# Gated cross-attention, feed-forward, and slot-routed expert layers over eight batches

A Trainium2 kernel in Tile, and a series of changes to it. Each change is traced through the code, then its result is given.

The kernel keeps all tokens in the resident SBUF tile `xall` and works through five scopes that open and close their own SBUF and PSUM pools. The first scope runs multi-query cross-attention per batch and head, and the second adds a gated feed-forward branch computed from the re-read input. The third scope pools tokens into 128 slot rows `o`. The expert scope then streams weight pieces through a five-slot ring and accumulates each group of four experts in the PSUM tile `yq` before adding it to `o`. The last scope attends from tokens back to the slots and stores the result. TensorE does the matmuls and transposes, VectorE, ScalarE and GpSimd do the rest of the arithmetic, and the framework orders them by tracking each tile's writers, readers and slots.

## The inputs

The reference program's inputs, by name, type and shape:

~~~text
x: float32 [8, 512, 512]
ctx_1024: float32 [8, 512, 512]
mask_BxS2_ik0: int32 [8, 512]
g_xattn: float32 [1]
g_ffn: float32 [1]
L0_xattn_gamma: float32 [512]
L0_xattn_ctx_gamma: float32 [512]
L0_xattn_Wq: float32 [512, 1024]
L0_xattn_Wkv: float32 [512, 128]
L0_xattn_Wout: float32 [1024, 512]
L0_xattn_Wff1: float32 [512, 4096]
L0_xattn_Wff2: float32 [2048, 512]
L0_ffn_slot_query: float32 [1, 16, 512]
L0_ffn_d_Wq: float32 [512, 512]
L0_ffn_d_Wk: float32 [512, 512]
L0_ffn_d_Wv: float32 [512, 512]
L0_ffn_d_Wo: float32 [512, 512]
L0_ffn_d_bq: float32 [512]
L0_ffn_d_bk: float32 [512]
L0_ffn_d_bv: float32 [512]
L0_ffn_d_bo: float32 [512]
L0_ffn_c_Wq: float32 [512, 512]
L0_ffn_c_Wk: float32 [512, 512]
L0_ffn_c_Wv: float32 [512, 512]
L0_ffn_c_Wo: float32 [512, 512]
L0_ffn_c_bq: float32 [512]
L0_ffn_c_bk: float32 [512]
L0_ffn_c_bv: float32 [512]
L0_ffn_c_bo: float32 [512]
L0_ffn_e_ln_g: float32 [16, 512]
L0_ffn_e_ln_b: float32 [16, 512]
L0_ffn_e_W1: float32 [16, 512, 2048]
L0_ffn_e_b1: float32 [16, 2048]
L0_ffn_e_Wg: float32 [16, 512, 2048]
L0_ffn_e_bg: float32 [16, 2048]
L0_ffn_e_W2: float32 [16, 2048, 512]
L0_ffn_e_b2: float32 [16, 512]
~~~

## The kernel

This version passes the check below.

~~~python
import math
from contextlib import ExitStack
import concourse.bass as bass
import concourse.tile as tile
from concourse import mybir
from concourse.masks import make_identity
from concourse._compat import with_exitstack
F32 = mybir.dt.float32
I32 = mybir.dt.int32
AF = mybir.ActivationFunctionType
ALU = mybir.AluOpType
AX = mybir.AxisListType
PSUM = bass.MemoryType.PSUM
P = 128
B, N, D = 8, 512, 512
NT = N // P
ND = D // P
XH, XD = 16, 64
XSCALE = XD ** -0.5
NHP = XH * XD // P
FF = 2048
NFC = FF // P
FH, FD = 16, 32
FSCALE = 1.0 / math.sqrt(FD)
NS = 16
NE = 16
EPS = 1e-5
MASKED = -1e38
LARGE = 3e38
@with_exitstack
def flamingo_block(
    ctx: ExitStack,
    tc: tile.TileContext,
    x, context, mask, g_xattn, g_ffn,
    gamma, ctx_gamma, Wq, Wkv, Wout, Wff1, Wff2,
    slot_query, d_Wq, d_Wk, d_Wv, d_Wo, d_bq, d_bk, d_bv, d_bo,
    c_Wq, c_Wk, c_Wv, c_Wo, c_bq, c_bk, c_bv, c_bo,
    e_ln_g, e_ln_b, e_W1, e_b1, e_Wg, e_bg, e_W2, e_b2,
    out,
):
    nc = tc.nc
    def rows(w):
        return w.rearrange("(c p) f -> p c f", p=P)
    const = ctx.enter_context(tc.tile_pool(name="const", bufs=1))
    resident = ctx.enter_context(tc.tile_pool(name="resident", bufs=1))
    xall = resident.tile([P, B, NT, D], F32, name="xall")
    def load_tokens(b):
        nc.sync.dma_start(xall[:, b], x[b].rearrange("(t p) d -> p t d", p=P))
    load_tokens(0)
    ident = const.tile([P, P], F32, name="ident")
    make_identity(nc, ident)
    neg_half = const.tile([P, B * NT], F32, name="neg_half")
    nc.gpsimd.memset(neg_half, -0.5)
    ones = const.tile([1, P], F32, name="ones")
    nc.gpsimd.memset(ones, 1.0)
    gates = const.tile([P, 2], F32, name="gates")
    nc.gpsimd.dma_start(gates[:, 0:1], g_xattn.partition_broadcast(P))
    nc.gpsimd.dma_start(gates[:, 1:2], g_ffn.partition_broadcast(P))
    nc.scalar.activation(gates, gates, AF.Tanh)
    tg_x, tg_f = gates[:, 0:1], gates[:, 1:2]
    vectors = [gamma, ctx_gamma, d_bq, d_bk, d_bv, c_bq, c_bk, c_bv]
    vec_rows = const.tile([4 * len(vectors), P], F32, name="vec_rows")
    for i, v in enumerate(vectors):
        nc.gpsimd.dma_start(vec_rows[4 * i : 4 * i + 4, :], v.rearrange("(g p) -> g p", p=P))
    vec = const.tile([P, 4 * len(vectors)], F32, name="vec")
    gammaT, ctx_gammaT, dbqT, dbkT, dbvT, cbqT, cbkT, cbvT = (
        vec[:, 4 * i : 4 * i + 4] for i in range(len(vectors))
    )
    mv1 = const.tile([P, B * NT, 2], F32, name="mv1")
    rs1 = const.tile([P, B * NT], F32, name="rs1")
    mv2 = const.tile([P, B * NT, 2], F32, name="mv2")
    rs2 = const.tile([P, B * NT], F32, name="rs2")
    mvy = const.tile([P, B * NT, 2], F32, name="mvy")
    rsy = const.tile([P, B * NT], F32, name="rsy")
    qt = const.tile([P, ND, FH * NS], F32, name="qt")
    bk_rows = const.tile([P, 2], F32, name="bk_rows")
    def col(t, k, n=1):
        return t[:, k : k + n]
    def stats(pool, srcs, mv, rs):
        n = len(srcs)
        st = pool.tile([P, NT, 6], F32, tag="bn", name="bn")
        for i, s in enumerate(srcs):
            nc.vector.bn_stats(st[:, i, :], s)
            nc.vector.bn_aggr(mv[:, i, :], st[:, i, :])
        ve = pool.tile([P, NT], F32, tag="ve", name="ve")
        nc.vector.tensor_scalar(ve[:, :n], mv[:, :, 1], EPS, None, ALU.add)
        nc.gpsimd.tensor_tensor(rs, ve[:, :n], neg_half[:, :n], ALU.pow)
    def normed(dst, src, mean, rstd):
        nc.vector.tensor_scalar(dst, src, mean, rstd, ALU.subtract, ALU.mult)
    def wide(v, *shape):
        for _ in shape:
            v = v.unsqueeze(len(v.shape))
        return v.to_broadcast([v.shape[0], v.shape[1], *shape])
    with ExitStack() as sa:
        aw = sa.enter_context(tc.tile_pool(name="aw", bufs=1))
        a1 = sa.enter_context(tc.tile_pool(name="a1", bufs=1))
        a2 = sa.enter_context(tc.tile_pool(name="a2", bufs=2))
        pp = sa.enter_context(tc.tile_pool(name="pp", bufs=8))
        sm = sa.enter_context(tc.tile_pool(name="sm", bufs=8))
        ps = sa.enter_context(tc.tile_pool(name="ps_a", bufs=2, space=PSUM))
        wkk = aw.tile([P, ND, 2, XD], F32, name="wkk")
        wv = aw.tile([P, ND, XD], F32, name="wv")
        wq = aw.tile([P, ND, XH * XD], F32, name="wq")
        wo = aw.tile([P, NHP, D], F32, name="wo")
        def load_context(b):
            cn = a1.tile([P, NT, D], F32, tag="cn", name=f"cn_{b}")
            nc.sync.dma_start(cn, context[b].rearrange("(t p) d -> p t d", p=P))
            mi = a1.tile([P, N], I32, tag="mi", name=f"mi_{b}")
            nc.sync.dma_start(mi, mask[b].partition_broadcast(P))
            return cn, mi
        def prep_norms(b, loaded):
            cn, mi = loaded
            k = b * NT
            mvc = sm.tile([P, NT, 2], F32, tag="mvc", name=f"mvc_{b}")
            rsc = sm.tile([P, NT], F32, tag="rsc", name=f"rsc_{b}")
            stats(sm, [cn[:, t] for t in range(NT)], mvc, rsc)
            stats(sm, [xall[:, b, t] for t in range(NT)], mv1[:, k : k + NT], rs1[:, k : k + NT])
            xn = a1.tile([P, NT, D], F32, tag="xn", name=f"xn_{b}")
            for t in range(NT):
                normed(cn[:, t], cn[:, t], mvc[:, t, 0:1], col(rsc, t))
                normed(xn[:, t], xall[:, b, t], mv1[:, k + t, 0:1], col(rs1, k + t))
            stats(sm, [xn[:, t] for t in range(NT)], mv2[:, k : k + NT], rs2[:, k : k + NT])
            for t in range(NT):
                normed(xn[:, t], xn[:, t], mv2[:, k + t, 0:1], col(rs2, k + t))
            bias = a2.tile([P, N], F32, tag="bias", name=f"bias_{b}")
            some = sm.tile([P, 1], F32, tag="some", name=f"some_{b}")
            some_r = sm.tile([P, 1], F32, tag="some_r", name=f"some_r_{b}")
            nc.vector.tensor_scalar(bias, mi, 0.0, None, ALU.not_equal, ALU.max, accum_out=some)
            nc.vector.reciprocal(some_r, some)
            nc.vector.tensor_mul(some, some, some_r)
            nc.vector.tensor_scalar(bias, bias, 1.0, -MASKED, ALU.subtract, ALU.mult)
            nc.vector.tensor_scalar(bias, bias, some, None, ALU.mult)
            return cn, xn, bias
        def transposed(dst, src, t, scale):
            tp = ps.tile([P, ND, P], F32, tag="mm", name="tp")
            for c in range(ND):
                nc.tensor.transpose(tp[:, c, :], src[:, t, c * P : (c + 1) * P], ident)
            nc.vector.tensor_tensor(dst[:, :, t * P : (t + 1) * P], tp, wide(scale, P), ALU.mult)
        def prep_kv(b, cn):
            cT = a1.tile([P, ND, N], F32, tag="cT", name=f"cT_{b}")
            for t in range(NT):
                transposed(cT, cn, t, ctx_gammaT)
            kT = a2.tile([P, N], F32, tag="kT", name=f"kT_{b}")
            kp = ps.tile([P, N], F32, tag="mm", name=f"kp_{b}")
            for c in range(ND):
                nc.tensor.matmul(
                    kp, lhsT=wkk[:, c].rearrange("p k d -> p (k d)"), rhs=cT[:, c, :],
                    start=(c == 0), stop=(c == ND - 1),
                )
            nc.scalar.copy(kT, kp)
            v = a2.tile([P, NT, XD], F32, tag="v", name=f"v_{b}")
            vp = ps.tile([P, NT, XD], F32, tag="mm", name=f"vp_{b}")
            for t in range(NT):
                for c in range(ND):
                    nc.tensor.matmul(
                        vp[:, t, :], lhsT=cT[:, c, t * P : (t + 1) * P], rhs=wv[:, c, :],
                        start=(c == 0), stop=(c == ND - 1),
                    )
            nc.scalar.copy(v, vp)
            return kT, v
        def prep_x(b, xn):
            xnT = a1.tile([P, ND, N], F32, tag="xnT", name=f"xnT_{b}")
            for t in range(NT):
                transposed(xnT, xn, t, gammaT)
            return xnT
        def queries(b, xnT):
            qT = a1.tile([P, NHP, N], F32, tag="qT", name=f"qT_{b}")
            for hp in range(NHP):
                qp = ps.tile([P, N], F32, tag="mm", name=f"qp_{b}_{hp}")
                for c in range(ND):
                    nc.tensor.matmul(
                        qp, lhsT=wq[:, c, hp * P : (hp + 1) * P], rhs=xnT[:, c, :],
                        start=(c == 0), stop=(c == ND - 1),
                    )
                if hp % 2:
                    nc.scalar.copy(qT[:, hp, :], qp)
                else:
                    nc.vector.tensor_copy(qT[:, hp, :], qp)
            return qT
        def attend(b, h, qT, kT, bias):
            probs = []
            r0 = XD * (h % 2)
            for t in range(NT):
                sp = ps.tile([P, N], F32, tag="sim", name=f"sim_{b}_{h}_{t}")
                nc.tensor.matmul(
                    sp, lhsT=qT[r0 : r0 + XD, h // 2, t * P : (t + 1) * P],
                    rhs=kT[r0 : r0 + XD, :], start=True, stop=True,
                )
                pr = pp.tile([P, N], F32, tag="pr", name=f"pr_{b}_{h}_{t}")
                nmx = sm.tile([P, 1], F32, tag="nmx", name="nmx")
                den = sm.tile([P, 1], F32, tag="den", name="den")
                nc.vector.tensor_tensor_reduce(
                    pr, sp, bias, -XSCALE, LARGE, ALU.add, ALU.min, nmx
                )
                nc.scalar.activation(pr, pr, AF.Exp, bias=nmx, scale=-1.0, accum_out=den)
                rden = sm.tile([P, 1], F32, tag="rden", name="rden")
                nc.vector.reciprocal(rden, den)
                nc.gpsimd.tensor_scalar(pr, pr, rden, None, ALU.mult)
                probs.append(pr)
            return probs
        def turn(b, h, probs):
            pT = a2.tile([P, NT, N], F32, tag="pT", name=f"pT_{b}_{h}")
            for t in range(NT):
                tp = ps.tile([P, NT, P], F32, tag="turn", name="turn")
                for j in range(NT):
                    nc.tensor.transpose(tp[:, j, :], probs[t][:, j * P : (j + 1) * P], ident)
                if t % 2:
                    nc.scalar.copy(pT[:, :, t * P : (t + 1) * P], tp)
                else:
                    nc.vector.tensor_copy(pT[:, :, t * P : (t + 1) * P], tp)
            return pT
        def weigh(b, h, pT, v, qT, av):
            r0 = XD * (h % 2)
            if h % 2 == 0:
                av = ps.tile([P, N], F32, tag="av", name=f"av_{b}_{h}")
            for j in range(NT):
                nc.tensor.matmul(
                    av[r0 : r0 + XD, :], lhsT=v[:, j, :], rhs=pT[:, j, :],
                    start=(j == 0), stop=(j == NT - 1),
                )
            if h % 2:
                nc.scalar.copy(qT[:, h // 2, :], av)
            return av
        def add_out(b, oT):
            for t in range(NT):
                op = ps.tile([P, D], F32, tag="mm", name=f"op_{b}_{t}")
                for hp in range(NHP):
                    nc.tensor.matmul(
                        op, lhsT=oT[:, hp, t * P : (t + 1) * P], rhs=wo[:, hp, :],
                        start=(hp == 0), stop=(hp == NHP - 1),
                    )
                nc.vector.scalar_tensor_tensor(
                    xall[:, b, t], op, tg_x, xall[:, b, t], ALU.mult, ALU.add
                )
        def carried_queries():
            dwq = a2.tile([P, ND, D], F32, tag="pT", name="dwq")
            dwk = a2.tile([P, ND, D], F32, tag="pT", name="dwk")
            nc.sync.dma_start(dwq, rows(d_Wq))
            nc.sync.dma_start(dwk, rows(d_Wk))
            sq = pp.tile([NS, D], F32, tag="pr", name="sq")
            nc.sync.dma_start(sq, slot_query[0])
            sqT = pp.tile([P, ND, NS], F32, tag="pr", name="sqT")
            tp = ps.tile([P, ND, NS], F32, tag="turn", name="sq_tp")
            for c in range(ND):
                nc.tensor.transpose(tp[:, c, :], sq[:, c * P : (c + 1) * P], ident[:NS, :NS])
            nc.vector.tensor_copy(sqT, tp)
            qp = ps.tile([P, 4, NS], F32, tag="turn", name="sq_qp")
            for g in range(4):
                for c in range(ND):
                    nc.tensor.matmul(
                        qp[:, g, :], lhsT=dwq[:, c, g * P : (g + 1) * P], rhs=sqT[:, c, :],
                        start=(c == 0), stop=(c == ND - 1),
                    )
            bdq = pp.tile([P, 4, 4, NS], F32, tag="pr", name="bdq")
            nc.vector.memset(bdq, 0.0)
            for r in range(4):
                s = slice(FD * r, FD * r + FD)
                nc.vector.tensor_tensor(bdq[s, :, r, :], qp[s], wide(dbqT[s], NS), ALU.add)
            wkT = [pp.tile([P, D], F32, tag="pr", name=f"wkT_{g}") for g in range(4)]
            for g in range(4):
                tp = ps.tile([P, ND, P], F32, tag="turn", name=f"wk_tp_{g}")
                for c in range(ND):
                    nc.tensor.transpose(tp[:, c, :], dwk[:, c, g * P : (g + 1) * P], ident)
                nc.scalar.copy(wkT[g], tp.rearrange("p c f -> p (c f)"))
            for c2 in range(2):
                tp = ps.tile([P, 2, FH * NS], F32, tag="turn", name=f"qt_{c2}")
                for i in range(2):
                    c = 2 * c2 + i
                    for g in range(4):
                        nc.tensor.matmul(
                            tp[:, i, g * 64 : (g + 1) * 64], lhsT=wkT[g][:, c * P : (c + 1) * P],
                            rhs=bdq[:, g].rearrange("p r s -> p (r s)"), start=True, stop=True,
                        )
                nc.vector.tensor_copy(qt[:, 2 * c2 : 2 * c2 + 2, :], tp)
            tp = ps.tile([P, 2], F32, tag="turn", name="bk_tp")
            for g in range(4):
                r0 = 64 * (g % 2)
                nc.tensor.matmul(
                    tp[r0 : r0 + 64, g // 2 : g // 2 + 1],
                    lhsT=bdq[:, g].rearrange("p r s -> p (r s)"), rhs=dbkT[:, g : g + 1],
                    start=True, stop=True,
                )
            nc.vector.tensor_copy(bk_rows, tp)
        loaded = load_context(0)
        for k in range(2):
            nc.gpsimd.dma_start(wkk[:, :, k, :], rows(Wkv[:, 0:XD]))
        nc.gpsimd.dma_start(wv, rows(Wkv[:, XD : 2 * XD]))
        nc.sync.dma_start(wq, rows(Wq))
        nc.sync.dma_start(wo, rows(Wout))
        vp = ps.tile([P, 4 * len(vectors)], F32, tag="mm", name="vec_p")
        nc.tensor.transpose(vp, vec_rows, ident[: 4 * len(vectors), : 4 * len(vectors)])
        nc.vector.tensor_copy(vec, vp)
        cn, xn, bias = prep_norms(0, loaded)
        carried_queries()
        for b in range(1, B):
            load_tokens(b)
        kT, v = prep_kv(0, cn)
        xnT = prep_x(0, xn)
        for b in range(B):
            qT = queries(b, xnT)
            nxt = None
            probs, pTs, av = {}, {}, None
            for h in range(XH + 2):
                if h < XH:
                    probs[h] = attend(b, h, qT, kT, bias)
                if 0 <= h - 1 < XH:
                    pTs[h - 1] = turn(b, h - 1, probs.pop(h - 1))
                if 0 <= h - 2 < XH:
                    av = weigh(b, h - 2, pTs.pop(h - 2), v, qT, av)
                if b + 1 < B:
                    if h == 1:
                        loaded = load_context(b + 1)
                    if h == 3:
                        ncn, nxn, nbias = prep_norms(b + 1, loaded)
                    if h == 10:
                        nxt = prep_kv(b + 1, ncn)
                    if h == 12:
                        xnT = prep_x(b + 1, nxn)
            add_out(b, qT)
            if b + 1 < B:
                (kT, v), bias = nxt, nbias
    with ExitStack() as sb:
        bw = sb.enter_context(tc.tile_pool(name="bw", bufs=1))
        b2 = sb.enter_context(tc.tile_pool(name="b2", bufs=2))
        b3 = sb.enter_context(tc.tile_pool(name="b3", bufs=3))
        ps = sb.enter_context(tc.tile_pool(name="ps_b", bufs=3, space=PSUM))
        ps1 = sb.enter_context(tc.tile_pool(name="ps_b1", bufs=1, space=PSUM))
        NW = 4
        WC = FF // NW
        w1a, w1g, w2 = [], [], []
        def prep(b):
            k = b * NT
            xnT = b2.tile([P, ND, N], F32, tag="xnT", name=f"xnTb_{b}")
            for t in range(NT):
                xt = b3.tile([P, D], F32, tag="xt", name=f"xt_{b}_{t}")
                nc.sync.dma_start(xt, x[b, t * P : (t + 1) * P, :])
                normed(xt, xt, mv1[:, k + t, 0:1], col(rs1, k + t))
                normed(xt, xt, mv2[:, k + t, 0:1], col(rs2, k + t))
                tp = ps1.tile([P, ND, P], F32, tag="tp", name=f"tpb_{b}_{t}")
                for c in range(ND):
                    nc.tensor.transpose(tp[:, c, :], xt[:, c * P : (c + 1) * P], ident)
                nc.vector.tensor_tensor(
                    xnT[:, :, t * P : (t + 1) * P], tp, wide(gammaT, P), ALU.mult
                )
                yield xnT
        def hidden(b, fc, xnT):
            k, f0 = fc // NW, (fc % NW) * P
            gp = ps.tile([P, N], F32, tag="ag", name=f"gp_{b}_{fc}")
            ap = ps.tile([P, N], F32, tag="ag", name=f"ap_{b}_{fc}")
            for dst, w in ((gp, w1g[k]), (ap, w1a[k])):
                for c in range(ND):
                    nc.tensor.matmul(
                        dst, lhsT=w[:, c, f0 : f0 + P], rhs=xnT[:, c, :],
                        start=(c == 0), stop=(c == ND - 1),
                    )
            sg = b3.tile([P, N], F32, tag="sg", name=f"sg_{b}_{fc}")
            nc.scalar.activation(sg, gp, AF.Silu)
            nc.vector.tensor_mul(sg, sg, ap)
            return sg
        def project(fc, gT, acc):
            for t in range(NT):
                nc.tensor.matmul(
                    acc[t], lhsT=gT[:, t * P : (t + 1) * P], rhs=w2[fc // NW][:, fc % NW, :],
                    start=(fc == 0), stop=(fc == NFC - 1),
                )
        preparing = prep(0)
        first = next(preparing)
        for k in range(NW):
            w1g.append(bw.tile([P, ND, WC], F32, name=f"w1g_{k}"))
            nc.sync.dma_start(w1g[k], rows(Wff1[:, FF + k * WC : FF + (k + 1) * WC]))
            w1a.append(bw.tile([P, ND, WC], F32, name=f"w1a_{k}"))
            nc.sync.dma_start(w1a[k], rows(Wff1[:, k * WC : (k + 1) * WC]))
            if k == 0:
                for _ in preparing:
                    pass
            w2.append(bw.tile([P, NW, D], F32, name=f"w2_{k}"))
            nc.sync.dma_start(w2[k], rows(Wff2[k * WC : (k + 1) * WC, :]))
        xnT = first
        behind = None
        def settle(b, fc, gT, acc):
            project(fc, gT, acc)
            if fc == NFC - 1:
                for t in range(NT):
                    nc.vector.scalar_tensor_tensor(
                        xall[:, b, t], acc[t], tg_x, xall[:, b, t], ALU.mult, ALU.add
                    )
        for b in range(B):
            acc = [
                ps1.tile([P, D], F32, tag=f"acc{t}", name=f"acc_{b}_{t}") for t in range(NT)
            ]
            nxt = None
            for fc in range(NFC):
                gT = hidden(b, fc, xnT)
                if behind is not None:
                    settle(*behind)
                behind = (b, fc, gT, acc)
                if b + 1 < B and fc >= NFC - 2 * NT and fc % 2 == 0:
                    preparing = preparing if nxt is not None else prep(b + 1)
                    nxt = next(preparing)
            xnT = nxt
        settle(*behind)
    RING = 5
    ring_scope = ExitStack()
    ring = ring_scope.enter_context(tc.tile_pool(name="ring", bufs=RING, side="right"))
    pieces = []
    for e in range(NE + 1):
        if e < NE:
            for c in range(ND):
                pieces.append(("w1", e, c))
                pieces.append(("wg", e, c))
        if e > 0:
            for q in range(4):
                pieces.append(("w2", e - 1, q))
    pieces_in = {}
    def fetch():
        if not pieces:
            return
        kind, e, i = piece = pieces.pop(0)
        t = ring.tile([P, 4, 512], F32, tag="piece", name=f"{kind}_{e}_{i}")
        if kind == "w2":
            nc.sync.dma_start(t, rows(e_W2[e, i * 512 : (i + 1) * 512, :]))
        else:
            w = e_W1 if kind == "w1" else e_Wg
            nc.sync.dma_start(t.rearrange("p q f -> p (q f)"), w[e, i * P : (i + 1) * P, :])
        pieces_in[piece] = t
    def norm_tokens(pool, b):
        y = pool.tile([P, NT, D], F32, tag="y", name=f"y_{b}")
        for t in range(NT):
            normed(y[:, t], xall[:, b, t], mvy[:, b * NT + t, 0:1], col(rsy, b * NT + t))
        return y
    def turn_tokens(pool, psum, b, y):
        yT = pool.tile([P, ND, N], F32, tag="yT", name=f"yT_{b}")
        for t in range(NT):
            tp = psum.tile([P, ND, P], F32, tag="tp", name=f"ytp_{b}_{t}")
            for c in range(ND):
                nc.tensor.transpose(tp[:, c, :], y[:, t, c * P : (c + 1) * P], ident)
            if t % 2:
                nc.scalar.copy(yT[:, :, t * P : (t + 1) * P], tp)
            else:
                nc.vector.tensor_copy(yT[:, :, t * P : (t + 1) * P], tp)
        return yT
    slots = ctx.enter_context(tc.tile_pool(name="slots", bufs=1))
    o = slots.tile([P, D], F32, name="o")
    def by_slot(a):
        return a.unsqueeze(1).to_broadcast([NS, B, D])
    with ExitStack() as sc:
        c1 = sc.enter_context(tc.tile_pool(name="c1", bufs=1))
        c2 = sc.enter_context(tc.tile_pool(name="c2", bufs=2))
        c4 = sc.enter_context(tc.tile_pool(name="c4", bufs=4))
        ps = sc.enter_context(tc.tile_pool(name="ps_c", bufs=2, space=PSUM))
        dwv = c1.tile([P, ND, D], F32, name="dwv")
        nc.sync.dma_start(dwv, rows(d_Wv))
        dwo = c1.tile([P, 4, D], F32, name="dwo")
        nc.sync.dma_start(dwo, rows(d_Wo))
        sqb = c1.tile([P, D], F32, name="sqb")
        nc.sync.dma_start(sqb, by_slot(slot_query[0]))
        dbo = c1.tile([P, D], F32, name="dbo")
        nc.sync.dma_start(dbo, d_bo.partition_broadcast(P))
        nc.gpsimd.tensor_tensor(sqb, sqb, dbo, ALU.add)
        for _ in range(RING):
            fetch()
        pooled = c1.tile([P, ND, FH, NS, B], F32, name="pooled")
        def slot_scores(b):
            k = b * NT
            stats(
                c4, [xall[:, b, t] for t in range(NT)], mvy[:, k : k + NT], rsy[:, k : k + NT]
            )
            y = norm_tokens(c2, b)
            yT = turn_tokens(c1, ps, b, y)
            probs = []
            for m in range(2):
                sp = ps.tile([P, N], F32, tag="sc", name=f"ssc_{b}_{m}")
                for c in range(ND):
                    nc.tensor.matmul(
                        sp, lhsT=qt[:, c, m * P : (m + 1) * P], rhs=yT[:, c, :],
                        start=(c == 0), stop=(c == ND - 1),
                    )
                pr = c4.tile([P, N], F32, tag="pr", name=f"spr_{b}_{m}")
                mx = c4.tile([P, 1], F32, tag="mx", name="smx")
                den = c4.tile([P, 1], F32, tag="den", name="sden")
                rden = c4.tile([P, 1], F32, tag="rden", name="srden")
                nc.vector.tensor_scalar(
                    pr, sp, bk_rows[:, m : m + 1], None, ALU.add, ALU.max, accum_out=mx
                )
                nc.vector.tensor_scalar(mx, mx, -FSCALE, None, ALU.mult)
                nc.scalar.activation(pr, pr, AF.Exp, bias=mx, scale=FSCALE, accum_out=den)
                nc.vector.reciprocal(rden, den)
                nc.gpsimd.tensor_scalar(pr, pr, rden, None, ALU.mult)
                probs.append(pr)
            return y, probs
        def slot_pool(b, y, probs):
            pT = c2.tile([P, NT, FH * NS], F32, tag="pT", name=f"spT_{b}")
            for m in range(2):
                tp = ps.tile([P, NT, P], F32, tag="tp", name=f"stp_{b}_{m}")
                for j in range(NT):
                    nc.tensor.transpose(tp[:, j, :], probs[m][:, j * P : (j + 1) * P], ident)
                nc.scalar.copy(pT[:, :, m * P : (m + 1) * P], tp)
            for half in range(2):
                pl = ps.tile([P, 2, FH, NS], F32, tag="pl", name=f"pl_{b}_{half}")
                for i in range(2):
                    c = 2 * half + i
                    for j in range(NT):
                        nc.tensor.matmul(
                            pl[:, i], lhsT=y[:, j, c * P : (c + 1) * P], rhs=pT[:, j, :],
                            start=(j == 0), stop=(j == NT - 1),
                        )
                nc.vector.tensor_copy(
                    pooled[:, 2 * half : 2 * half + 2, :, :, b].rearrange("p c h s -> p (c h) s"),
                    pl.rearrange("p c h s -> p (c h) s"),
                )
        behind = None
        for b in range(B):
            now = slot_scores(b)
            if behind is not None:
                slot_pool(*behind)
            behind = (b, *now)
        slot_pool(*behind)
        mp = ps.tile([P, 4, P], F32, tag="sc", name="mp")
        for g in range(4):
            for c in range(ND):
                for r in range(4):
                    h = 4 * g + r
                    nc.tensor.matmul(
                        mp[FD * r : FD * r + FD, g, :], lhsT=dwv[:, c, h * FD : (h + 1) * FD],
                        rhs=pooled[:, c, h].rearrange("p s b -> p (s b)"),
                        start=(c == 0), stop=(c == ND - 1),
                    )
        mT = c1.tile([P, 4, P], F32, name="mT")
        nc.vector.tensor_tensor(mT, mp, wide(dbvT, P), ALU.add)
        op = ps.tile([P, D], F32, tag="sc", name="o_p")
        for g in range(4):
            nc.tensor.matmul(
                op, lhsT=mT[:, g, :], rhs=dwo[:, g, :], start=(g == 0), stop=(g == 3)
            )
        nc.vector.tensor_add(o, op, sqb)
    cw = ctx.enter_context(tc.tile_pool(name="cw", bufs=1))
    with ExitStack() as se:
        e1 = se.enter_context(tc.tile_pool(name="e1", bufs=1))
        e2 = se.enter_context(tc.tile_pool(name="e2", bufs=2))
        ps = se.enter_context(tc.tile_pool(name="ps_e", bufs=2, space=PSUM))
        ps1 = se.enter_context(tc.tile_pool(name="ps_e1", bufs=1, space=PSUM))
        lng = e1.tile([P, D], F32, name="lng")
        nc.gpsimd.dma_start(lng, by_slot(e_ln_g))
        lnb = e1.tile([P, D], F32, name="lnb")
        nc.gpsimd.dma_start(lnb, by_slot(e_ln_b))
        b2b = e1.tile([P, D], F32, name="b2b")
        nc.gpsimd.dma_start(b2b, by_slot(e_b2))
        mvo = e1.tile([P, 1, 2], F32, name="mvo")
        rso = e1.tile([P, 1], F32, name="rso")
        stats(e1, [o], mvo, rso)
        hs = e1.tile([P, D], F32, name="hs")
        normed(hs, o, mvo[:, 0, 0:1], rso)
        nc.vector.tensor_mul(hs, hs, lng)
        nc.vector.tensor_add(hs, hs, lnb)
        nc.gpsimd.tensor_tensor(o, o, b2b, ALU.add)
        hT = e1.tile([P, ND, P], F32, name="hT")
        tp = ps1.tile([P, ND, P], F32, tag="tp", name="h_tp")
        for c in range(ND):
            nc.tensor.transpose(tp[:, c, :], hs[:, c * P : (c + 1) * P], ident)
        nc.vector.tensor_copy(hT, tp)
        held = [e1.tile([P, 4, 4, 32], F32, name=f"held_{j}") for j in range(4)]
        for j in range(4):
            nc.vector.memset(held[j], 0.0)
        def expert_in(e):
            g0 = 32 * (e // 4)
            act = []
            for nm, bvec in (("w1", e_b1), ("wg", e_bg)):
                bt = e2.tile([P, 512], F32, tag=f"b_{nm}", name=f"b_{nm}_{e}")
                nc.gpsimd.dma_start(
                    bt,
                    bvec[e].rearrange("(q f) -> q f", q=4).unsqueeze(1).to_broadcast([4, 32, 512]),
                )
                act.append((ps.tile([P, 512], F32, tag=nm, name=f"p_{nm}_{e}"), bt))
            for c in range(ND):
                for i, nm in enumerate(("w1", "wg")):
                    w = pieces_in.pop((nm, e, c))
                    for q in range(4):
                        nc.tensor.matmul(
                            act[i][0][32 * q : 32 * q + 32, :], lhsT=hT[:, c, g0 : g0 + 32],
                            rhs=w[:, q, :], start=(c == 0), stop=(c == ND - 1),
                        )
                    fetch()
            for p, bt in act:
                nc.vector.tensor_add(bt, p, bt)
                nc.scalar.activation(bt, bt, AF.Silu)
            t = act[0][1]
            nc.vector.tensor_mul(t, t, act[1][1])
            return t
        def expert_out(e, t, yq):
            j = e % 4
            if j == 0:
                yq = ps.tile([P, D], F32, tag="yq", name=f"yq_{e}")
            tp = ps1.tile([P, 4, 4, 32], F32, tag="tp", name=f"t_tp_{e}")
            for k in range(4):
                nc.tensor.transpose(
                    tp[:, k].rearrange("p q m -> p (q m)"), t[:, k * P : (k + 1) * P], ident
                )
            nc.vector.tensor_copy(held[j][:, :, :, 8 * j : 8 * j + 8], tp[:, :, :, 8 * j : 8 * j + 8])
            for q in range(4):
                w = pieces_in.pop(("w2", e, q))
                for k in range(4):
                    nc.tensor.matmul(
                        yq[32 * k : 32 * k + 32, :], lhsT=held[j][:, k, q, :], rhs=w[:, k, :],
                        start=(j == 0 and q == 0), stop=(j == 3 and q == 3),
                    )
                fetch()
            if j == 3:
                own = o[32 * (e // 4) : 32 * (e // 4) + 32, :]
                for k in range(4):
                    nc.vector.tensor_add(own, yq[32 * k : 32 * k + 32, :], own)
            return yq
        cwq, cwk, cwv, cwo = (
            cw.tile([P, ND, D], F32, name=f"cw{n}") for n in ("q", "k", "v", "o")
        )
        cbo = cw.tile([P, D], F32, name="cbo")
        yq, t = None, None
        for e in range(NE + 1):
            new = expert_in(e) if e < NE else None
            if e > 0:
                yq = expert_out(e - 1, t, yq)
            t = new
            if e == 1:
                for w, src in ((cwq, c_Wq), (cwk, c_Wk), (cwv, c_Wv), (cwo, c_Wo)):
                    nc.gpsimd.dma_start(w, rows(src))
                nc.gpsimd.dma_start(cbo, c_bo.partition_broadcast(P))
    ring_scope.close()
    with ExitStack() as sd:
        d1 = sd.enter_context(tc.tile_pool(name="d1", bufs=1))
        d2 = sd.enter_context(tc.tile_pool(name="d2", bufs=2))
        d3 = sd.enter_context(tc.tile_pool(name="d3", bufs=3))
        ps = sd.enter_context(tc.tile_pool(name="ps_d", bufs=2, space=PSUM))
        nc.vector.tensor_scalar(cbo, cbo, tg_f, None, ALU.mult)
        wqT = d1.tile([P, 4, D], F32, name="wqT")
        for g in range(4):
            tp = ps.tile([P, ND, P], F32, tag="tp", name=f"wq_tp_{g}")
            for c in range(ND):
                nc.tensor.transpose(tp[:, c, :], cwq[:, c, g * P : (g + 1) * P], ident)
            nc.scalar.copy(wqT[:, g, :], tp.rearrange("p c f -> p (c f)"))
        oT = d1.tile([P, ND, P], F32, name="oT")
        tp = ps.tile([P, ND, P], F32, tag="tp", name="o_tp")
        for c in range(ND):
            nc.tensor.transpose(tp[:, c, :], o[:, c * P : (c + 1) * P], ident)
        nc.vector.tensor_copy(oT, tp)
        spread = []
        for nm, w, bias in (("k", cwk, cbkT), ("v", cwv, cbvT)):
            kp = ps.tile([P, 4, NS, B], F32, tag="mm", name=f"{nm}_p")
            for g in range(4):
                for c in range(ND):
                    nc.tensor.matmul(
                        kp[:, g].rearrange("p s b -> p (s b)"), lhsT=w[:, c, g * P : (g + 1) * P],
                        rhs=oT[:, c, :], start=(c == 0), stop=(c == ND - 1),
                    )
            bd = d1.tile([P, 4, B, 4, NS], F32, name=f"bd_{nm}")
            nc.vector.memset(bd, 0.0)
            for r in range(4):
                s = slice(FD * r, FD * r + FD)
                for g in range(4):
                    nc.vector.tensor_scalar(
                        bd[s, g, :, r, :].rearrange("p b s -> p s b"), kp[s, g],
                        bias[s, g : g + 1], None, ALU.add,
                    )
            spread.append(bd)
        bdk, bdv = spread
        def slot_side(b):
            kt = d2.tile([P, ND, FH * NS], F32, tag="kt", name=f"kt_{b}")
            for half in range(2):
                kp = ps.tile([P, 2, FH * NS], F32, tag="mm", name=f"ktp_{b}_{half}")
                for i in range(2):
                    c = 2 * half + i
                    for g in range(4):
                        nc.tensor.matmul(
                            kp[:, i, g * 64 : (g + 1) * 64], lhsT=wqT[:, g, c * P : (c + 1) * P],
                            rhs=bdk[:, g, b].rearrange("p r s -> p (r s)"), start=True, stop=True,
                        )
                nc.scalar.copy(kt[:, 2 * half : 2 * half + 2, :], kp)
            br = d2.tile([1, FH * NS], F32, tag="br", name=f"br_{b}")
            bp = ps.tile([1, FH * NS], F32, tag="mm", name=f"br_p_{b}")
            for g in range(4):
                nc.tensor.matmul(
                    bp[:, g * 64 : (g + 1) * 64], lhsT=cbqT[:, g : g + 1],
                    rhs=bdk[:, g, b].rearrange("p r s -> p (r s)"), start=True, stop=True,
                )
            nc.vector.tensor_copy(br, bp)
            vt = d2.tile([P, 2, D], F32, tag="vt", name=f"vt_{b}")
            for m in range(2):
                vp = ps.tile([P, D], F32, tag="mm", name=f"vtp_{b}_{m}")
                for i in range(2):
                    g = 2 * m + i
                    nc.tensor.matmul(
                        vp[64 * i : 64 * i + 64, :],
                        lhsT=bdv[:, g, b].rearrange("p r s -> p (r s)"), rhs=cwo[:, g, :],
                        start=True, stop=True,
                    )
                nc.vector.tensor_copy(vt[:, m, :], vp)
            return kt, br, vt
        def token_scores(b, t, yT, kt, br):
            sp = ps.tile([P, FH, NS], F32, tag="sc", name=f"sc_{b}_{t}")
            spf = sp.rearrange("p h s -> p (h s)")
            for c in range(ND):
                nc.tensor.matmul(
                    spf, lhsT=yT[:, c, t * P : (t + 1) * P], rhs=kt[:, c, :],
                    start=(c == 0), stop=False,
                )
            nc.tensor.matmul(spf, lhsT=ones, rhs=br, start=False, stop=True)
            mx = d3.tile([P, FH], F32, tag="mx", name="mx")
            den = d3.tile([P, FH], F32, tag="den", name="den_d")
            rden = d3.tile([P, FH], F32, tag="rden", name="rden_d")
            pr = d3.tile([P, FH, NS], F32, tag="pr", name=f"pr_{b}_{t}")
            nc.vector.tensor_reduce(mx, sp, AX.X, ALU.max)
            nc.vector.tensor_tensor(pr, sp, wide(mx, NS), ALU.subtract)
            nc.scalar.activation(pr, pr, AF.Exp, scale=FSCALE)
            nc.vector.tensor_reduce(den, pr, AX.X, ALU.add)
            nc.vector.reciprocal(rden, den)
            nc.gpsimd.tensor_tensor(pr, pr, wide(rden, NS), ALU.mult)
            nc.gpsimd.tensor_tensor(xall[:, b, t], xall[:, b, t], cbo, ALU.add)
            return pr
        def token_out(b, t, pr, vt):
            prf = pr.rearrange("p h s -> p (h s)")
            tp = ps.tile([P, 2, P], F32, tag="tp", name=f"ptp_{b}_{t}")
            for m in range(2):
                nc.tensor.transpose(tp[:, m, :], prf[:, m * P : (m + 1) * P], ident)
            pT = d3.tile([P, 2, P], F32, tag="pT", name=f"pT_{b}_{t}")
            nc.scalar.copy(pT, tp)
            op = ps.tile([P, D], F32, tag="out", name=f"out_{b}_{t}")
            for m in range(2):
                nc.tensor.matmul(
                    op, lhsT=pT[:, m, :], rhs=vt[:, m, :], start=(m == 0), stop=(m == 1)
                )
            nc.vector.scalar_tensor_tensor(
                xall[:, b, t], op, tg_f, xall[:, b, t], ALU.mult, ALU.add
            )
            nc.sync.dma_start(out[b, t * P : (t + 1) * P, :], xall[:, b, t])
        y = norm_tokens(d2, 0)
        yT = turn_tokens(d2, ps, 0, y)
        kt, br, vt = slot_side(0)
        behind = []
        for b in range(B):
            for t in range(NT):
                pr = token_scores(b, t, yT, kt, br)
                behind.append((b, t, pr, vt))
                if b + 1 < B and t == 0:
                    y = norm_tokens(d2, b + 1)
                if b + 1 < B and t == 1:
                    nyT = turn_tokens(d2, ps, b + 1, y)
                if b + 1 < B and t == 2:
                    nxt = slot_side(b + 1)
                if len(behind) > 1:
                    token_out(*behind.pop(0))
            if b + 1 < B:
                yT, (kt, br, vt) = nyT, nxt
        token_out(*behind.pop(0))
_INS = [
    "x", "ctx_1024", "mask_BxS2_ik0", "g_xattn", "g_ffn",
    "L0_xattn_gamma", "L0_xattn_ctx_gamma", "L0_xattn_Wq", "L0_xattn_Wkv", "L0_xattn_Wout",
    "L0_xattn_Wff1", "L0_xattn_Wff2",
    "L0_ffn_slot_query", "L0_ffn_d_Wq", "L0_ffn_d_Wk", "L0_ffn_d_Wv", "L0_ffn_d_Wo",
    "L0_ffn_d_bq", "L0_ffn_d_bk", "L0_ffn_d_bv", "L0_ffn_d_bo",
    "L0_ffn_c_Wq", "L0_ffn_c_Wk", "L0_ffn_c_Wv", "L0_ffn_c_Wo",
    "L0_ffn_c_bq", "L0_ffn_c_bk", "L0_ffn_c_bv", "L0_ffn_c_bo",
    "L0_ffn_e_ln_g", "L0_ffn_e_ln_b", "L0_ffn_e_W1", "L0_ffn_e_b1", "L0_ffn_e_Wg",
    "L0_ffn_e_bg", "L0_ffn_e_W2", "L0_ffn_e_b2",
]
_OUTS = [((B, N, D), "float32")]
def kernel(**inputs):
    import numpy as _np
    import concourse.bacc as _bacc
    import concourse.tile as _tile
    from concourse import mybir as _mybir
    from concourse.bass_utils import run_bass_kernel_spmd as _run
    nc = _bacc.Bacc("TRN2", target_bir_lowering=False, num_devices=1)
    arrays, args = {}, []
    for name in _INS:
        a = _np.ascontiguousarray(inputs[name])
        arrays[f"in_{name}_dram"] = a
        args.append(
            nc.dram_tensor(
                f"in_{name}_dram", a.shape, _mybir.dt.from_np(a.dtype), kind="ExternalInput"
            ).ap()
        )
    for i, (shape, dtype) in enumerate(_OUTS):
        dt = _mybir.dt.from_np(_np.dtype(dtype))
        args.append(nc.dram_tensor(f"out_{i}_dram", shape, dt, kind="ExternalOutput").ap())
    with _tile.TileContext(nc) as tc:
        flamingo_block(tc, *args)
    r = _run(nc, [arrays], core_ids=[0])
    return r.results[0]["out_0_dram"]
~~~

## The check

Each version is built for the chip and then run in the instruction-level simulator with its race detector on. The run must end, and the outputs must be finite and agree with the reference within bounds. A version can fail by a data race (a PSUM bank conflict among them), a semaphore race, a deadlock, NaN or inf, wrong values, a read of memory that it has not written, or a refusal by the build. The simulator fills memory that was never written with NaN and refuses most reads of bytes that still belong to an earlier tile. Tile gives a tile its slot at its first write; tiles of one tag take their slots in the order in which the code first writes them, while other ready work may be reordered; a deadlock over slots is found when the kernel is built.

## Change 1, to the kernel above

~~~diff
--- before.py
+++ after.py
@@ -545,6 +545,10 @@
         nc.gpsimd.dma_start(lnb, by_slot(e_ln_b))
         b2b = e1.tile([P, D], F32, name="b2b")
         nc.gpsimd.dma_start(b2b, by_slot(e_b2))
+        fold = e1.tile([P, 32], F32, name="fold")
+        nc.vector.tensor_add(fold, ident[:, 0:32], ident[:, 32:64])
+        for i in (2, 3):
+            nc.vector.tensor_add(fold, fold, ident[:, 32 * i : 32 * i + 32])
         mvo = e1.tile([P, 1, 2], F32, name="mvo")
         rso = e1.tile([P, 1], F32, name="rso")
         stats(e1, [o], mvo, rso)
@@ -589,7 +593,7 @@
         def expert_out(e, t, yq):
             j = e % 4
             if j == 0:
-                yq = ps.tile([P, D], F32, tag="yq", name=f"yq_{e}")
+                yq = ps1.tile([P, D], F32, tag="yq", name=f"yq_{e}")
             tp = ps1.tile([P, 4, 4, 32], F32, tag="tp", name=f"t_tp_{e}")
             for k in range(4):
                 nc.tensor.transpose(
~~~

The change builds a `[P, 32]` tile `fold` in `e1` from four column blocks of `ident`, and moves the accumulator `yq` from the two-buffer pool `ps` to the one-buffer pool `ps1`. Two things are to be checked: whether each group's reads of `yq` free its slot before the next group's first matmul needs it, and whether `fold` fits in SBUF and reads only written columns of `ident`.

Each group of four experts first writes its `yq` at `j == 0`, for e = 0, 4, 8 and 12. It issues 4 × 4 × 4 = 64 matmuls into the tile, and at `j == 3` four `nc.vector.tensor_add(own, yq[32 * k : 32 * k + 32, :], own)` read it. Those adds stand before the next call of `expert_out`, and they need only the group's own 64 matmuls and `o`. The next group's first matmul into `yq` waits for the four adds, and none of the adds waits for the next group's matmuls into `yq`, so one slot closes no circle. PSUM holds `w1` and `wg` twice plus `tp` and `yq` once, six of eight banks.

`fold` is 32 F32 columns, 128 bytes a partition. The open pools with it come to about 173 KiB, below the roughly 208 KiB usable. `make_identity` writes all of `ident`, which is `[P, P]`, and the slices 0:32, 32:64, 64:96 and 96:128 stay inside it. Each later add reads `fold` after a tracked earlier write.

Verdict: it passes the check.

Result: the version passed the check.

## Change 2, on top of change 1

~~~diff
--- before.py
+++ after.py
@@ -565,6 +565,7 @@
         held = [e1.tile([P, 4, 4, 32], F32, name=f"held_{j}") for j in range(4)]
         for j in range(4):
             nc.vector.memset(held[j], 0.0)
+        yall = ps1.tile([P, D], F32, tag="yall", name="yall")
         def expert_in(e):
             g0 = 32 * (e // 4)
             act = []
@@ -609,9 +610,10 @@
                     )
                 fetch()
             if j == 3:
-                own = o[32 * (e // 4) : 32 * (e // 4) + 32, :]
-                for k in range(4):
-                    nc.vector.tensor_add(own, yq[32 * k : 32 * k + 32, :], own)
+                ye = e2.tile([P, D], F32, tag="ye", name=f"ye_{e}")
+                nc.scalar.copy(ye, yq)
+                g0 = 32 * (e // 4)
+                nc.tensor.matmul(yall[g0 : g0 + 32, :], lhsT=fold, rhs=ye, start=True, stop=True)
             return yq
         cwq, cwk, cwv, cwo = (
             cw.tile([P, ND, D], F32, name=f"cw{n}") for n in ("q", "k", "v", "o")
@@ -627,6 +629,7 @@
                 for w, src in ((cwq, c_Wq), (cwk, c_Wk), (cwv, c_Wv), (cwo, c_Wo)):
                     nc.gpsimd.dma_start(w, rows(src))
                 nc.gpsimd.dma_start(cbo, c_bo.partition_broadcast(P))
+        nc.vector.tensor_add(o, yall, o)
     ring_scope.close()
     with ExitStack() as sd:
         d1 = sd.enter_context(tc.tile_pool(name="d1", bufs=1))
~~~

The change copies each finished `yq` to `ye`, sums its four partition blocks by a matmul with `fold` into a quadrant of `yall`, and adds `yall` to `o` after the expert loop. Two things are to be checked: whether the four folding matmuls write every partition of `yall` before the add reads it, and whether `fold` as `lhsT` yields the same sum as the replaced adds.

The branch `j == 3` is taken for e = 3, 7, 11 and 15, where `g0` is 0, 32, 64 and 96. Each folding matmul writes 32 partitions by 512 columns, so the four cover all 128 partitions of `yall`. `start=True` clears written-bits only in the bank and quadrant it writes, and each quadrant is written once. `nc.vector.tensor_add(o, yall, o)` depends on all four matmuls. `nc.scalar.copy(ye, yq)` reads the whole accumulator after its 64 matmuls, and the next group's first matmul waits for that copy. PSUM uses 4 banks for `ps` and 3 for `ps1`.

`fold` adds the four 32-column blocks of `ident`, so `fold[p, m]` is 1 where p mod 32 equals m and 0 elsewhere. The Trainium skill, page "TensorE: Matmul & The Clock Gate", gives a matmul as `lhsT.T @ rhs`. Row `g0` + m of `yall` is therefore `ye` rows m, 32 + m, 64 + m and 96 + m summed, the rows the former adds put into `own`. The final add brings each group into `o` once.

Verdict: it passes the check.

Result: the version passed the check.

## Change 3, on top of change 2

~~~diff
--- before.py
+++ after.py
@@ -466,7 +466,7 @@
                 c4, [xall[:, b, t] for t in range(NT)], mvy[:, k : k + NT], rsy[:, k : k + NT]
             )
             y = norm_tokens(c2, b)
-            yT = turn_tokens(c1, ps, b, y)
+            yT = turn_tokens(c2, ps, b, y)
             probs = []
             for m in range(2):
                 sp = ps.tile([P, N], F32, tag="sc", name=f"ssc_{b}_{m}")
~~~

The change allocates the transposed tokens `yT` in `slot_scores` from the two-buffer pool `c2` instead of the one-buffer pool `c1`. Two things are to be checked: whether the score matmuls that read a `yT` finish before its slot is rewritten two batches later, and whether `c1`, `c2` and `c4` fit in a partition of SBUF beside `xall`, `ring` and the other open pools.

The four copies in `turn_tokens` write a `yT`, and 2 × 4 = 8 matmuls with `rhs=yT[:, c, :]` read it inside the same `slot_scores(b)`. With two buffers, batch b + 2 takes the slot of batch b. Its first copy waits until those eight matmuls are done, and they depend on nothing from a later batch. The reuse is ordered.

Now the bytes per partition, small tiles padded to 32. `const` takes about 6.9 KiB, `xall` 8 × 4 × 512 × 4 = 64 KiB, `ring` 5 × 8 = 40 KiB and `o` 2 KiB. `c1` keeps `dwv` 8, `dwo` 8, `sqb` 2, `dbo` 2, `pooled` 32 and `mT` 2, which is 54 KiB. `c2` holds `y` 8, `pT` 4 and `yT` 8, twice, which is 40 KiB. That is 206.9 KiB.

`c4`, the last SBUF pool opened, needs 4 × (2048 + 96 + 4 × 32) = 9088 bytes. The Trainium skill, page "SBUF — State Buffer", gives about 208 KiB usable. Roughly 1 KiB remains, so `c4` cannot be placed.

Verdict: the build refuses it.

Result: the version was refused by the build.

~~~text
ValueError: Not enough space for pool "c4" with 8.875 kb per partition, max_allocated=0 in MemoryType.SB. There was 0.90625 kb per partition left
  Pool allocated at kernel.py:449
  line 791, in kernel: flamingo_block(tc, *args)
~~~
